# A change to a kernel

A Trainium2 kernel in raw Bass. Each change is traced through the code before it is run; then its result is given, and at the end why.

## The inputs

The reference program's inputs, by name, type and shape:

~~~text
x: float32 [4, 256, 256]
ctx_512: float32 [4, 256, 64]
mask_SxS2_bk1: bool [256, 256]
mask_BxS2_bf0: bool [4, 256]
L0_attn_wq: float32 [256, 2048]
L0_attn_wk: float32 [256, 512]
L0_attn_wv: float32 [256, 512]
L0_attn_wo: float32 [2048, 256]
L0_xattn_Wq: float32 [64, 64]
L0_xattn_bq: float32 [64]
L0_xattn_Wk: float32 [64, 64]
L0_xattn_bk: float32 [64]
L0_ffn_weight: float32 [256, 256]
L0_ffn_scale: float32 [256]
L0_ffn_expert_masks: float32 [32, 256, 256]
L0_ffn_router_w: float32 [32, 256]
~~~

## The kernel

This version passes the check below. Parts that the changes do not touch are left out, as marked.

~~~python
import concourse.bass as bass
from concourse import mybir
from contextlib import ExitStack
B, S, H = 4, 256, 256
NH, NG, D = 16, 4, 128
HG = NH // NG
CHUNK, NCH, TOPK = 32, 8, 4
E_N = 32
CTX = 64
P = 128
KC = H // P
TT = S // P
NT = B * TT
STEPS = NG * 2
NA = NT - TT
EXTRA = NA - 1
SEGS = EXTRA + E_N
ROW = 264
EPS = 1e-5
SCALE = float(D) ** -0.5
NEG = -1.0e30
MARK, PICKED = 2.0e38, 3.0e38
NCAND = NCH - 1
MARK0 = 400
USES = {0: ["K", "Q", "V0", "V1"], 1: ["Q"], 2: ["K", "Q"], 3: ["Q"],
        4: ["K", "Q"], 5: ["Q"], 6: ["K", "Q"], 7: ["Q"]}
USE0 = {l: sum(len(USES[m]) for m in range(l)) for l in range(9)}
ROPE0 = {l: sum(u in ("K", "Q") for m in range(l) for u in USES[m]) for l in range(9)}
N_USE, N_ROPE, PRE = USE0[8], ROPE0[8], 3
SLICES = ["K", "Q0", "V", "Q1", "O0", "Q2", "Q3", "O1", "O2", "O3"]
LATE_HI = {0: 6, 1: 7, 2: 8, 3: 9}
LATE_LO = {0: 5, 1: 6, 2: 7, 3: 8, 4: 9}
XN_UNIT = 2048.0
LAST = B - 1
RING = 22
LAST_POST = {0: 0, 1: 1, 2: 4, 3: 7}
AT_LOGITS, AT_COUNTS, AT_TABLES, AT_COLUMNS = 3, 4, 5, 6
HALVES = (4, 6)
STAGED_AT = {"product": 2, "x1": 5, "exp": 8, "std": 11, "rows": 16, "counts": 17}
MULTIPLIED_AT = {"product": 2, "rows": 11, "logits": 14, "counts": 15, "perm": 17}
EARLY_MASKS = 18
def program(nc, x, ctxT, smask, kmask, wq, wk, wv, wo, xw, ffw, ffscale, masks, tables, consts, causal, out, scratch):
    fp32, f32r, bf16, fp16 = mybir.dt.float32, mybir.dt.float32r, mybir.dt.bfloat16, mybir.dt.float16
    u32, i32, u8 = mybir.dt.uint32, mybir.dt.int32, mybir.dt.uint8
    ALU, ACT, AX = mybir.AluOpType, mybir.ActivationFunctionType, mybir.AxisListType
    with ExitStack() as ctx:
        def sb(name, shape, dt=fp32):
            return ctx.enter_context(nc.sbuf_tensor(name, shape, dt))
        def pb(name, shape, dt=fp32):
            return ctx.enter_context(nc.psum_tensor(name, shape, dt))
        def sem(name):
            return ctx.enter_context(nc.semaphore(name))
# ... lines 53 to 58 left out
        for i, name in enumerate(SLICES):
            raw[name] = exp_flat[:, i * 2048:(i + 1) * 2048].bitcast(fp32) if i < 8 else spill[:, (i - 8) * 1024:(i - 7) * 1024]
        w_hi = sb("w_hi", [P, len(SLICES), 1024], f32r)
        w_lo = sb("w_lo", [P, len(SLICES), 1024], f32r)
        rows = sb("rows", [P, NT, ROW])
        xscore = sb("xscore", [P, NT, ROW])
        xnrow = sb("xnrow", [P, TT, H])
        xnT_hi = sb("xnT_hi", [P, KC, S], f32r)
# ... lines 67 to 71 left out
        pp = sb("pp", [P, 4, 384])
        probs, pT = pp[:, 0:2], pp[:, 2:4]
        oT_hi = sb("oT_hi", [P, 2, S], f32r)
        oT_lo = sb("oT_lo", [P, 2, S], f32r)
# ... lines 76 to 111 left out
        last_i = sb("last_i", [P, E_N + 1], i32)
# ... lines 113 to 133 left out
        nm = [small[:, 4 * i:4 * i + 4] for i in range(2)]
        top = small[:, 408:424].rearrange("p (h n) -> p h n", h=2)
        sums = [small[:, 16 + 4 * i:20 + 4 * i] for i in range(2)]
# ... lines 137 to 156 left out
        sc = banks[:, 2:6]
# ... lines 158 to 165 left out
        w_hi_ready, w_lo_ready = sem("w_hi_ready"), sem("w_lo_ready")
# ... lines 167 to 170 left out
        scores_ready, row_min_ready, exp_ready, probs_ready = sem("scores_ready"), sem("row_min_ready"), sem("exp_ready"), sem("probs_ready")
        probsT_in_bank, probsT_ready = sem("probsT_in_bank"), sem("probsT_ready")
# ... lines 173 to 186 left out
        setup_by_pe, setup_by_act, setup_by_dve = sem("setup_by_pe"), sem("setup_by_act"), sem("setup_by_dve")
# ... lines 188 to 194 left out
        def use(b, l, name):
            return PRE + N_USE * b + USE0[l] + USES[l].index(name)
        def bank(l, name):
            return (PRE + USE0[l] + USES[l].index(name)) % 2
        def rope(b, l, name):
            return PRE + N_ROPE * b + ROPE0[l] + (0 if name == "K" or l % 2 else 1)
        def need(eng, s, n):
            if not isinstance(n, int) or n > 0:
                eng.wait_ge(s, n)
        def batches(eng, body):
            body(0, True, False)
            with eng.Fori(1, B - 1) as b:
                body(b, False, False)
            body(B - 1, False, True)
        def w(name, part):
            t = w_hi if part == 0 else w_lo
            return t[:, SLICES.index(name), :]
        PARTS = ((0, 0), (0, 1), (1, 0))
        def load_seg(engine, table, n, top):
            return nc.values_load_multi_w_load_instructions(
                seg_i[0:1, table, 0:n], engines=[engine], min_val=0, max_val=top,
                skip_runtime_bounds_check_because="a tile is a count of at most NA - 1 bounds, and an expert ends ahead of a bound below the rows' number")[1]
        def staged(j):
            return stage_x[j % RING]
        def copy_last_x(copy, kc, done):
            src = banks[:, last_bank[kc], :].rearrange("p (x t n) -> p t n x", x=2, t=TT)
            dst = last_x[:, kc, :].rearrange("p (t n x) -> p t n x", t=TT, x=2)[:, :, 0:P, :]
            copy(dst, src).then_inc(done, 1)
        block = ctx.enter_context(nc.Block())
        def read_back(eng, m):
            eng.dma_start(xscore[:, 2 * m:2 * m + 2, :], scratch[2 * m * P:2 * (m + 1) * P].rearrange("(i p) n -> p i n", p=P)).then_inc(back[m], 16)
        @block.sync
        def _(sp):
# ... lines 228 to 231 left out
            def load_w(i):
                sp.dma_start(raw[SLICES[i]], wsrc[SLICES[i]]).then_inc(weight_loaded[i], 16)
# ... lines 234 to 237 left out
            for i in range(2, len(SLICES)):
                load_w(i)
                if i == 3:
                    sp.dma_start(rows[:, TT:NT, 0:H], xr[:, TT:NT]).then_inc(x_rest_loaded, 16)
            sp.wait_ge(tl["scattered"], 16 * NA)
            for m in range(NA // 2):
                read_back(sp, m)
            sp.wait_ge(lb["summed"], 1)
            sp.dma_start(out[NA * P:NT * P].rearrange("(i p) n -> p i n", p=P), xscore[:, NA:NT, 0:H]).then_inc(lb["written"], 16)
            sp.wait_ge(lb["written"], 16)
        @block.gpsimd
        def _(pool):
            def inverse_std(mv_, rstd_, s_in, n, s_out, s_add):
                pool.wait_ge(s_in, n)
                nc.gpsimd.tensor_tensor(rstd_, mv_[:, :, 1], eps2, ALU.add).then_inc(s_add, 1)
                pool.wait_ge(s_add, n)
                nc.gpsimd.tensor_tensor(rstd_, rstd_, neg_half2, ALU.pow).then_inc(s_out, 1)
            def rotate(i, r, n_, width, dst):
                sw = swap[:, i % 2, 0:width, :]
                pool.wait_ge(proj_read_by_act, n_ + 1)
                nc.gpsimd.tensor_tensor(sw, sw, (sin_sb if width == 1 else sinq_sb)[:, :].unsqueeze(1).to_broadcast([P, width, S]), ALU.mult).then_inc(sin_part_ready, 1)
                pool.wait_ge(proj_read_by_dve, r + 1)
                pool.wait_ge(sin_part_ready, r + 1)
                nc.gpsimd.tensor_tensor(dst, dst, sw, ALU.add).then_inc(rotation_done, 1)
# ... lines 262 to 274 left out
            def load_masks(i):
                pool.wait_ge(w_lo_ready, i + 1)
                pool.dma_start(experts[:, 4 * i:4 * i + 4].rearrange("p e k o -> p (e k o)"),
                               masks[:, 4 * i * KC * H:4 * (i + 1) * KC * H]).then_inc(masks_loaded, 16)
            load_masks(0)
            load_masks(1)
            def body(b, first, last):
                for l in range(STEPS):
                    v = b * STEPS + l
                    if first and l in (3, 5, 7):
                        pool.wait_ge(masks_loaded, 16 * (l - 1))
                        load_masks(l - 1)
                        load_masks(l)
                    if not (last and l >= 6):
                        for name in USES[l]:
                            if name in ("K", "Q"):
                                r = rope(b, l, name)
                                i = PRE + ROPE0[l] + (0 if name == "K" or l % 2 else 1)
                                n_ = use(b, l, name)
                                if name == "K":
                                    g = (l // 2 + 1) % NG
                                    rotate(i, r, n_, 1, kt[:, g % 2:g % 2 + 1, 0:S])
                                else:
                                    if last and l == AT_COUNTS:
                                        scatters(0, NA // 2)
                                    rotate(i, r, n_, 2, qt[:, l % 2])
                                    if last and l == AT_COUNTS:
                                        scatters(NA // 2, NA)
                    if last and l == 2:
                        inverse_std(mv2, rstd2, stats2_ready, 2 * (b - 1) + 2, rstd2_ready, var_eps2_ready)
                    if l == 0:
                        pool.wait_ge(masks_loaded, 32 * (b + 1))
                    if first and l == 0:
                        pool.wait_ge(dve_ternary, 4)
                    e_ap = experts[:, bass.ds(b * STEPS + l, 1), :, :].rearrange("p a k o -> p (a k o)")
                    nc.gpsimd.tensor_tensor(e_ap, e_ap, tern_h[:, :], ALU.mult).then_inc(experts_ready, 1)
                    if l == 3 and not last:
                        inverse_std(mv, rstd, stats_ready, b + 2, rstd_ready, var_eps_ready)
                    if not first and l in ((1,) if last else (1, 4)):
                        inverse_std(mv2, rstd2, stats2_ready, 2 * (b - 1) + (1 if l == 1 else 2), rstd2_ready, var_eps2_ready)
                    if not first and not last and l == 2:
                        cross_scores(b - 1)
            def scatters(i0, i1):
                pool.wait_ge(tl["places"], 1)
                for i in range(i0, i1):
                    nc.gpsimd.indirect_dma_start(scratch, bass.IndirectOffsetOnAxis(slot_u[:, i:i + 1], 0),
                                                 rows[:, i, :], None).then_inc(tl["scattered"], 16)
            def normalise_pair(m):
                pool.wait_ge(back[m], 16)
                for i in (2 * m, 2 * m + 1):
                    n_ = nc.gpsimd.tensor_scalar(row_pairs[m][:, i % 2, :], xscore[:, i, 0:H], xscore[:, i, 260:261],
                                                 xscore[:, i, 259:260], ALU.mult, ALU.add)
                n_.then_inc(tl["normed"], 1)
            def cross_scores(p):
                pool.wait_ge(x1_normed, p + 1)
                if isinstance(p, int) and p == 0:
                    pool.wait_ge(setup_by_act, 8)
                nc.gpsimd.tensor_tensor(post[:, :, :], post[:, :, :], xscore[:, bass.ds(TT * p, TT), 0:S], ALU.mult).then_inc(cross_scored, 1)
                pool.wait_ge(cross_scored, 2 * p + 1)
                pool.wait_ge(mask_bias_ready, 2 * p + 2)
                nc.gpsimd.tensor_tensor(post[:, :, :], post[:, :, :], bias_x[:, :, :], ALU.add).then_inc(cross_scored, 1)
# ... lines 336 to 347 left out
        def _(act):
            act.dma_start(con_all[:, :], consts).then_inc(consts_loaded, 16)
            act.dma_start(xw_all[:, :], xw).then_inc(cross_loaded, 16)
            act.dma_start(ctx_sb, ctxT).then_inc(cross_loaded, 16)
            def split_hi(i):
                act.wait_ge(weight_loaded[i], 16)
                nc.scalar.activation(w_hi[:, i, :], raw[SLICES[i]], ACT.Copy).then_inc(w_hi_ready, 1)
            def copy_ot(dst, s_):
                nc.scalar.activation(dst, ot[:, :], ACT.Copy).then_inc(s_, 1)
            def halves(i, r, n_, bk, width):
                act.wait_ge(proj_filled, n_ + 1)
                need(act, rotation_done, r - 1)
                src = proj[:, bk, 0:width * S].rearrange("p (h s) -> p h s", h=width)
                nc.scalar.activation(swap[0:64, i % 2, 0:width, :], src[64:128], ACT.Copy)
                nc.scalar.activation(swap[64:128, i % 2, 0:width, :], src[0:64], ACT.Copy).then_inc(proj_read_by_act, 1)
            split_hi(0)
            act.wait_ge(xnT_in_bank, 1)
            copy_ot(xnT_hi[:, :, :].rearrange("p k s -> p (k s)"), xnT_hi_ready)
            split_hi(1)
            halves(0, 0, 0, 0, 1)
            split_hi(2)
            halves(1, 1, 1, 1, 2)
            halves(2, 2, 2, 0, 2)
            split_hi(3)
            spare = [sc[:, 2, :], sc[:, 3, :], y[:, :, :].rearrange("p t n -> p (t n)"), ot[:, :]]
            for i in range(4):
                act.wait_ge(setup_by_pe, i + 1)
                nc.scalar.activation(xqk[:, i % 2, (i // 2) * 512:(i // 2 + 1) * 512], spare[i][0:CTX, :], ACT.Identity,
                                     bias=xb_sb[:, i % 2:i % 2 + 1]).then_inc(setup_by_act, 1)
            for i in range(NT // 2):
                act.wait_ge(setup_by_pe, 5 + i)
                nc.scalar.activation(xscore[:, 2 * i:2 * i + 2, 0:S], spare[i].rearrange("p (t n) -> p t n", t=2), ACT.Copy,
                                     scale=CTX ** -0.5).then_inc(setup_by_act, 1)
                if i == 0:
                    split_hi(4)
            split_hi(5)
            def body(b, first, last):
                for l in range(STEPS):
                    v = b * STEPS + l
                    def swaps():
                        if not (last and l >= 6):
                            for name in USES[l]:
                                if name in ("K", "Q"):
                                    i = PRE + ROPE0[l] + (0 if name == "K" or l % 2 else 1)
                                    halves(i, rope(b, l, name), use(b, l, name), bank(l, name), 1 if name == "K" else 2)
                    if last and l == 2:
                        post_act(b - 1, 3)
                    if not first and not last and l == 7:
                        post_act(b - 1, 6)
                    swaps()
                    if last and l == AT_COLUMNS:
                        act.wait_ge(tl["expert_columns"], 1)
                        nc.scalar.activation(expT[:, 0:4 * P], proj[:, 0], ACT.Copy)
                        nc.scalar.activation(expT[:, 4 * P:NA * P], proj[:, 1, 0:(NA - 4) * P], ACT.Copy).then_inc(tl["expT"], 1)
                    if l == 5 and not last:
                        act.wait_ge(xnT_in_bank, b + 2)
                        nc.scalar.activation(xnT_hi[:, :, :].rearrange("p k s -> p (k s)"), proj[:, bank(6, "K"), :], ACT.Copy).then_inc(xnT_hi_ready, 1)
                    if not (first and l == 0):
                        act.wait_ge(probsT_in_bank, v)
                        need(act, product_in_bank, v - 1)
                        qq = (l - 1) % 2
                        nc.scalar.activation(pT[:, :, :], sc[:, 2 * qq:2 * qq + 2, 0:384], ACT.Copy).then_inc(probsT_ready, 1)
                    need(act, probsT_in_bank, v)
                    q = l % 2
                    for h in range(2):
                        act.wait_ge(row_min_ready, 2 * v + h + 1)
                        nc.scalar.activation(probs[:, h, 0:P], sc[:, 2 * q + h, 0:P], ACT.Exp, bias=nm[q][:, h:h + 1],
                                             scale=-1.0, accum_out=sums[q][:, h:h + 1])
                        last_i = nc.scalar.activation(probs[:, h, P:384], sc[:, 2 * q + h, P:384], ACT.Exp,
                                                      bias=nm[q][:, 2 + h:3 + h], scale=-1.0, accum_out=sums[q][:, 2 + h:3 + h])
                    last_i.then_inc(exp_ready, 1)
                    if last and l == AT_LOGITS:
                        post_act(b - 1, 6, proj[:, bank(4, "K"), :])
                    def product_hi():
                        act.wait_ge(product_in_bank, v)
                        need(act, output_added, v - 1)
                        copy_ot(oT_hi[:, :, :].rearrange("p k s -> p (k s)"), oT_hi_ready)
                    if not (first and l == 0):
                        product_hi()
                    act.wait_ge(recips_ready, v + 1)
                    for h in range(2):
                        nc.scalar.activation(probs[:, h, 0:P], probs[:, h, 0:P], ACT.Copy, scale=rsum[q][:, h:h + 1])
                        last_i = nc.scalar.activation(probs[:, h, P:384], probs[:, h, P:384], ACT.Copy, scale=rsum[q][:, 2 + h:3 + h])
                    last_i.then_inc(probs_ready, 1)
                    if first and l in LATE_HI:
                        split_hi(LATE_HI[l])
                    if l == 0:
                        for i, name in enumerate(("V0", "V1")):
                            act.wait_ge(proj_filled, use(b, 0, name) + 1)
                            nc.scalar.activation(values[:, i, :], proj[:, bank(0, name), :], ACT.Copy).then_inc(proj_read_by_act, 1)
                    if last and l == AT_LOGITS:
                        post_act(b - 1, 7)
                    if not first and not last and l != 6:
                        post_act(b - 1, l)
            def post_act(p, l, x2T=ot):
                if l == 3:
                    act.wait_ge(cross_max_ready, p + 1)
                    late = isinstance(p, int) and p >= B - 2
                    for t in range(TT):
                        i = nc.scalar.activation(post[:, t, :], post[:, t, :], ACT.Exp, bias=xnm[:, t:t + 1],
                                                 scale=rstd2[:, t:t + 1] if late else 1.0, accum_out=xsum[:, t:t + 1])
                    i.then_inc(cross_exp_ready, 1)
                if l == 6:
                    act.wait_ge(x2T_in_bank, p + 1)
                    nc.scalar.activation(post[:, :, :].rearrange("p k s -> p (k s)"), x2T[:, :], ACT.Copy).then_inc(x2T_ready, 1)
                if l == 7:
                    act.wait_ge(expert_ready, p + 1)
                    for t in range(TT):
                        i = nc.scalar.activation(logit[:, t, :], logit[:, t, :], ACT.Exp, bias=lnm[:, t:t + 1],
                                                 accum_out=lsum[:, t:t + 1])
                    i.then_inc(logit_exp_ready, 1)
            def sorted_hi(m):
                act.wait_ge(tl["transposed"], m + 1)
                nc.scalar.activation(sortedT[:, 0, :, 2 * m * P:2 * (m + 1) * P],
                                     banks[:, sort_bank[m], :].rearrange("p (k s) -> p k s", k=KC), ACT.Copy,
                                     scale=XN_UNIT).then_inc(tl["sortedT_hi"], 1)
            batches(act, body)
            V = B * STEPS
            sorted_hi(0)
            act.wait_ge(probsT_in_bank, V)
            act.wait_ge(product_in_bank, V - 1)
            nc.scalar.activation(pT[:, :, :], sc[:, 2:4, 0:384], ACT.Copy).then_inc(probsT_ready, 1)
            sorted_hi(1)
            sorted_hi(2)
# ... lines 472 to 475 left out
            post_act(LAST, 6)
            nc.scalar.activation(last_rows[:, :, 0, :], last_y[:, :, :], ACT.Copy, scale=XN_UNIT).then_inc(lb["rows_hi"], 1)
            post_act(LAST, 7)
            act.wait_ge(lb["x_in_bank"], 1)
# ... lines 480 to 484 left out
        def _(dve):
            def tt(out_, a, b_, op):
                return nc.vector.tensor_tensor(out_, a, b_, op)
            def carrier():
                dve.sem_inc(pace, 1)
            class Chain:
                def __init__(self, s, per):
                    self.s, self.per, self.base, self.n = s, per, 0, 0
                def at(self, base):
                    self.base, self.n = base, 0
                def count(self, ins):
                    self.n += 1
                    ins.then_inc(self.s, 1)
                def wait(self, carry=False):
                    dve.wait_ge(self.s, self.base + self.n)
                    if carry:
                        carrier()
                def __call__(self, ins, carry=False):
                    self.count(ins)
                    self.wait(carry)
            def split_lo(i):
                dve.wait_ge(w_hi_ready, i + 1)
                nc.vector.tensor_tensor(w_lo[:, i, :], raw[SLICES[i]], w_hi[:, i, :].bitcast(fp32), ALU.subtract).then_inc(w_lo_ready, 1)
            def row_stats(chain, src, bn_, mv_, done):
                carrier()
                for t in range(TT):
                    i = nc.vector.bn_stats(bn_[:, t, :], src[:, t, :])
                chain(i, carry=True)
                for t in range(TT):
                    i = nc.vector.bn_aggr(mv_[:, t, :], bn_[:, t, :])
                i.then_inc(done, 1)
            def row_apply(src, dst, mv_, rstd_, done):
                for t in range(TT):
                    i = nc.vector.tensor_scalar(dst[:, t, :], src[:, t, :], mv_[:, t, 0:1], rstd_[:, t:t + 1], ALU.subtract, ALU.mult)
                i.then_inc(done, 1)
            LN_N = 1
            ln = Chain(dve_norm, LN_N)
            def norm_stats(b):
                ln.at(b * LN_N)
                if isinstance(b, int) and b == 0:
                    dve.wait_ge(x0_loaded, 16)
                else:
                    dve.wait_ge(x_rest_loaded, 16)
                row_stats(ln, rows[:, bass.ds(TT * b, TT), 0:H], bn, mv, stats_ready)
            def norm_apply(b):
                need(dve, xnT_in_bank, b)
                dve.wait_ge(rstd_ready, b + 1)
                row_apply(rows[:, bass.ds(TT * b, TT), 0:H], xnrow, mv, rstd, normed_rows_ready)
            def xt_lo(bank_):
                return nc.vector.tensor_tensor(xnT_lo[:, :, :].rearrange("p k s -> p (k s)"), bank_,
                                               xnT_hi[:, :, :].rearrange("p k s -> p (k s)").bitcast(fp32), ALU.subtract).then_inc(xnT_lo_ready, 1)
            def times_cos(n_, bk, width, dst):
                dve.wait_ge(proj_read_by_act, n_ + 1)
                tt(dst, proj[:, bk, 0:width * S].rearrange("p (h s) -> p h s", h=width),
                   (cos_sb if width == 1 else cosq_sb)[:, :].unsqueeze(1).to_broadcast([P, width, S]), ALU.mult).then_inc(proj_read_by_dve, 1)
            def chunk_sums(g, r):
                dve.wait_ge(rotation_done, r + 1)
                nc.vector.tensor_reduce(kt[:, g % 2, S:S + NCH], kt[:, g % 2, 0:S].rearrange("p (n c) -> p n c", c=CHUNK),
                                        AX.X, ALU.add).then_inc(chunk_sums_ready, 1)
# ... lines 544 to 551 left out
            norm_apply(0)
            split_lo(0)
            dve.wait_ge(xnT_in_bank, 1)
            dve.wait_ge(xnT_hi_ready, 1)
            xt_lo(ot[:, :])
            split_lo(1)
            dve.wait_ge(tables_loaded, 16)
            dve.wait_ge(causal_loaded, 16)
            nc.vector.tensor_copy(id_bf[:, :], id_sb[:, :])
            nc.vector.tensor_copy(id_h[:, :], id_sb[:, :])
            nc.vector.tensor_copy(ct_bf[:, :, :].rearrange("p a b -> p (a b)"), ct_f).then_inc(setup_by_dve, 1)
            times_cos(0, 0, 1, kt[:, 0:1, 0:S])
            times_cos(1, 1, 2, qt[:, 0])
            chunk_sums(0, 0)
            times_cos(2, 0, 2, qt[:, 1])
            for i in range(2, 5):
                split_lo(i)
            def ternary():
                dve.wait_ge(ffn_loaded, 32)
                nc.vector.tensor_scalar(tern_flat, tern_flat, 2.0, 1.0, ALU.mult, ALU.min).then_inc(dve_ternary, 1)
                dve.wait_ge(dve_ternary, 1)
                nc.vector.tensor_scalar(tern_flat, tern_flat, -1.0, 12582912.0, ALU.max, ALU.add).then_inc(dve_ternary, 1)
                dve.wait_ge(dve_ternary, 2)
                nc.vector.tensor_scalar(tern_flat, tern_flat, 12582912.0, None, ALU.subtract).then_inc(dve_ternary, 1)
                dve.wait_ge(dve_ternary, 3)
                nc.vector.tensor_copy(tern_h[:, :], tern_flat).then_inc(dve_ternary, 1)
            SM_N, SM_0 = 4, 1
            sm = Chain(dve_softmax, SM_N)
            def softmax_max(v, l):
                q = l % 2
                s2 = sc[:, 2 * q:2 * q + 2, :]
                sm.at(v * SM_N + SM_0)
                dve.wait_ge(scores_ready, v + 1)
                sm.count(tt(gate[:, :, 0:NCAND], cand.unsqueeze(1).to_broadcast([P, 2, NCAND]), s2[:, :, 384:384 + NCAND], ALU.subtract))
                nc.vector.tensor_reduce(nm[q][:, 0:2], s2[:, :, 0:P], AX.X, ALU.min)
                sm.wait(carry=True)
                for h in range(2):
# ... lines 589 to 596 left out
                for h in range(2):
                    view = s2[:, h, P:384].rearrange("p (n c) -> p n c", c=CHUNK)
                    nc.vector.tensor_tensor_reduce(out=view, in0=view, in1=selb[:, h].unsqueeze(2).to_broadcast([P, NCH, CHUNK]),
                                                       scale=1.0, scalar=3.0e38, op0=ALU.add, op1=ALU.min, accum_out=nm[q][:, 2 + h:3 + h]).then_inc(row_min_ready, 1)
            def reciprocals(v, l):
                dve.wait_ge(exp_ready, v + 1)
                nc.vector.reciprocal(rsum[l % 2], sums[l % 2]).then_inc(recips_ready, 1)
            def ot_lo(v1):
                dve.wait_ge(oT_hi_ready, v1 + 1)
                tt(oT_lo[:, :, :].rearrange("p k s -> p (k s)"), ot[:, :], oT_hi[:, :, :].rearrange("p k s -> p (k s)").bitcast(fp32),
                   ALU.subtract).then_inc(oT_lo_ready, 1)
            def body(b, first, last):
                for l in range(STEPS):
# ... lines 610 to 623 left out
                    def cosines():
                        if not (last and l >= 6):
                            for name in USES[l]:
                                if name == "K":
                                    g = (l // 2 + 1) % NG
                                    times_cos(use(b, l, name), bank(l, name), 1, kt[:, g % 2:g % 2 + 1, 0:S])
                                if name == "Q":
                                    times_cos(use(b, l, name), bank(l, name), 2, qt[:, l % 2])
# ... lines 632 to 634 left out
                        dve.wait_ge(xnT_hi_ready, b + 2)
                        xt_lo(proj[:, bank(6, "K"), :])
                    cosines()
                    if last and l == 2:
                        post_dve(b - 1, 4)
                    reciprocals(v, l)
                    if last and l == 2:
                        second_stats(b - 1)
                    if not (first and l == 0):
                        ot_lo(v - 1)
                    if "K" in USES[l] and not (last and l >= 6):
                        chunk_sums((l // 2 + 1) % NG, rope(b, l, "K"))
                    if first and l == 0:
                        ternary()
                    if first and l in LATE_LO:
                        split_lo(LATE_LO[l])
                    if l == 4 and not last:
                        norm_apply(b + 1)
                    if not first and not last:
                        post_dve(b - 1, l)
                    if l == 3 and not last:
                        norm_stats(b + 1)
                    if last and l == 0:
                        post_dve(b - 1, 0)
                    if last and l == 1:
                        post_dve(b - 1, 1)
                        post_dve(b - 1, 2)
                        post_dve(b - 1, 3)
                    if last and l == AT_LOGITS:
                        take_logits(b - 1, proj[:, bank(4, "K"), :])
                        post_dve(b - 1, 7)
# ... lines 666 to 668 left out
            POST_N = 7
            pc = Chain(dve_post, POST_N)
            def top_weight(p):
                dve.wait_ge(logit_exp_ready, p + 1)
                nc.vector.tensor_scalar(lsum, lsum, XN_UNIT, None, ALU.mult).then_inc(unit_ready, 1)
                dve.wait_ge(unit_ready, p + 1)
                nc.vector.reciprocal(rows[:, bass.ds(TT * p, TT), 257:258].rearrange("p t a -> p (t a)"), lsum).then_inc(row_facts_ready, 1)
            def take_logits(p, bank_=ot):
                dve.wait_ge(logits_in_bank, p + 1)
                nc.vector.tensor_copy(logit, bank_[:, 0:TT * E_N].rearrange("p (t e) -> p t e", t=TT)).then_inc(logits_read, 1)
            def second_stats(p):
                dve.wait_ge(x2_ready, p + 1)
                row_stats(pc, rows[:, bass.ds(TT * p, TT), 0:H], bn2, mv2, stats2_ready)
            def post_dve(p, l):
# ... lines 683 to 700 left out
                if l == 2 and late:
# ... lines 702 to 708 left out
                    for t in range(TT):
                        i = nc.vector.tensor_tensor_reduce(out=post[:, t, :], in0=post[:, t, :], in1=bias_x[:, t, :], scale=1.0,
                                                           scalar=2 * NEG, op0=ALU.add, op1=ALU.max, accum_out=xmx[:, t:t + 1])
                    i.then_inc(cross_scored, 1)
                if l == 3:
                    dve.wait_ge(cross_scored, 2 * p + 2)
                    pc.at(base + 1)
                    if late:
                        pc.count(nc.vector.nop())
                        dve.wait_ge(rstd2_ready, 2 * p + 1)
                        nc.vector.scalar_tensor_tensor(xnm, xmx, -1.0, rstd2, ALU.mult, ALU.mult).then_inc(cross_max_ready, 1)
                    else:
                        pc(nc.vector.tensor_reduce(xmx, post[:, :, :], AX.X, ALU.max))
                        nc.vector.tensor_scalar(xnm, xmx, -1.0, None, ALU.mult).then_inc(cross_max_ready, 1)
# ... lines 723 to 760 left out
            def one_hot():
                tc.count(nc.vector.tensor_copy(rows[:, :, 258], token))
                tc.count(nc.vector.memset(rows[:, :, 261:264], 0.0))
                nc.vector.memset(tile_f[:, 0:1], 0.0)
                dve.wait_ge(expert_ready, B - 1)
                tt(oh3, rows[:, 0:NA, 256].unsqueeze(2).to_broadcast([P, NA, E_N]), iota_e.unsqueeze(1).to_broadcast([P, NA, E_N]),
                   ALU.is_equal).then_inc(tl["onehot"], 1)
# ... lines 768 to 794 left out
            def sorted_masks(j0, j1):
                dve.wait_ge(tl["expT"], 1)
                for j in range(j0, j1):
                    e = j - EXTRA
                    nc.vector.tensor_scalar(stage_m[:, j], expT[:, (j + 1) * P:(j + 2) * P] if e < 0 else expT[:, bass.ds(sorted_at[e], P)],
                                            edge_e[:, j:j + 1] if e < 0 else float(e), None, ALU.is_equal).then_inc(tl["masked"], 1)
            def sorted_lo(m):
                dve.wait_ge(tl["sortedT_hi"], m + 1)
                nc.vector.scalar_tensor_tensor(sortedT[:, 1, :, 2 * m * P:2 * (m + 1) * P],
                                               banks[:, sort_bank[m], :].rearrange("p (k s) -> p k s", k=KC), XN_UNIT,
                                               sortedT[:, 0, :, 2 * m * P:2 * (m + 1) * P],
                                               ALU.mult, ALU.subtract).then_inc(tl["sortedT"], 1)
            batches(dve, body)
            V = B * STEPS
            def stage(j):
                if j == 0:
                    dve.wait_ge(tl["masked"], SEGS)
                if j <= EXTRA:
                    dve.wait_ge(tl["sortedT"], (j + 1) // 2 + 1 if j < EXTRA else NA // 2)
                if j >= RING:
                    dve.wait_ge(tl["segment"], j - RING + 1)
                e = j - EXTRA
                src = sortedT[:, :, :, (j + 1) * P:(j + 2) * P] if e < 0 else sortedT[:, :, :, bass.ds(sorted_at[e], P)]
                tt(staged(j).rearrange("p x k n -> p (x k) n"), src.rearrange("p x k n -> p (x k) n"),
                   stage_m[:, j].unsqueeze(1).to_broadcast([P, 2 * KC, P]), ALU.mult).then_inc(tl["staged"], 1)
            def finish(i):
                if i == 0:
                    dve.wait_ge(tl["segment"], SEGS)
                nc.vector.scalar_tensor_tensor(weighted[:, i, :], sums_flat[:, i * H:(i + 1) * H], xscore[:, i, 257:258],
                                               fs_sb[:, :], ALU.mult, ALU.mult).then_inc(tl["scaled"], 1)
                dve.wait_ge(tl["scaled"], i + 1)
                tt(xscore[:, i, 0:H], weighted[:, i, :], xscore[:, i, 0:H], ALU.add).then_inc(tl["finished"], 1)
# ... lines 827 to 830 left out
            def stages(upto):
                while done[0] < upto:
                    stage(done[0])
                    done[0] += 1
# ... lines 835 to 871 left out
            lc(nc.vector.scalar_tensor_tensor(last_i[:, 1:E_N], last_ends[:, 0:E_N - 1], 2.0, last_start[:, 1:E_N], ALU.mult, ALU.add))
            nc.vector.tensor_copy(last_i[:, E_N:E_N + 1], last_edge).then_inc(lb["tables"], 1)
            dve.wait_ge(lb["x_in_bank"], 2)
            dve.wait_ge(lb["cleared"], 1)
# ... lines 876 to 894 left out
        def _(pe):
            mm = nc.tensor.matmul
            spare = [sc[:, 2, :], sc[:, 3, :], y[:, :, :].rearrange("p t n -> p (t n)"), ot[:, :]]
            def transposes(src, bank_):
                for t in range(TT):
                    for kc in range(KC):
                        i = nc.tensor.transpose(bank_[:, kc * S + t * P:kc * S + (t + 1) * P], src[:, t, kc * P:(kc + 1) * P], id_sb[:, :])
                return i
            def idle_products(n):
                for _ in range(n):
                    mm(y_flat, idle_bf[:, 0:P], idle_bf, start=True, stop=True)
# ... lines 906 to 911 left out
            def cross_queries():
                pe.wait_ge(cross_loaded, 32)
                for i in (0, 1, 2, 3):
                    if i == 3:
                        pe.wait_ge(xnT_lo_ready, 1)
                    mm(spare[i][0:CTX, :], xw_sb[:, i % 2, :], ctx_sb[:, (i // 2) * 512:(i // 2 + 1) * 512],
                       start=True, stop=True).then_inc(setup_by_pe, 1)
            def cross_products():
                for i in range(NT):
                    if i % 4 == 0:
                        pe.wait_ge(setup_by_act, 2 + i // 2)
                    bb, t = i // TT, i % TT
                    xs = mm(spare[i // 2][:, (i % 2) * S:(i % 2 + 1) * S], xqk[:, 0, bb * S + t * P:bb * S + (t + 1) * P],
                            xqk[:, 1, bb * S:(bb + 1) * S], start=True, stop=True)
                    if i % 2:
                        xs.then_inc(setup_by_pe, 1)
            def dve_seen(n_, b, l, name):
                if isinstance(n_, int) and n_ < PRE:
                    return n_ - 1
                before = [u for m in range(l + 1) for u in USES[m]][:USE0[l] + USES[l].index(name)]
                if not before:
                    return PRE + N_ROPE * b - 1
                return PRE + N_ROPE * b + sum(u in ("K", "Q") for u in before[:-1])
            def project(name, b, l, n_, bk, g):
# ... lines 936 to 942 left out
                elif name == "Q":
                    for h in range(2):
                        hh = 2 * (l % 2) + h
                        for n, (a, c) in enumerate(PARTS):
                            for kc in range(KC):
                                i = mm(proj[:, bk, h * S:(h + 1) * S], w(f"Q{g}", a)[:, kc * 512 + hh * D:kc * 512 + (hh + 1) * D],
                                       (xnT_hi if c == 0 else xnT_lo)[:, kc, :], start=(n + kc == 0), stop=(n == 2 and kc == KC - 1))
                else:
                    t = int(name[1])
                    for n, (a, c) in enumerate(PARTS):
                        for kc in range(KC):
                            i = mm(proj[:, bk, :], (xnT_hi if c == 0 else xnT_lo)[:, kc, t * P:(t + 1) * P],
                                   w("V", a)[:, kc * 512:(kc + 1) * 512], start=(n + kc == 0), stop=(n == 2 and kc == KC - 1))
                i.then_inc(proj_filled, 1)
            def scores(v, l):
                q, g = l % 2, l // 2
                need(pe, probsT_ready, v - 1)
                for h in range(2):
                    bk = sc[:, 2 * q + h, :]
                    mm(bk[:, 0:P], qt[:, q, h, 0:P], kt[:, g % 2, 0:P], start=True, stop=False)
                    mm(bk[:, 0:P], id_bf[:, :], cau_bf[:, :], start=False, stop=True)
                    mm(bk[:, P:P + S + NCH], qt[:, q, h, P:S], kt[:, g % 2, :], start=True, stop=False)
                    i = mm(bk[:, S:S + P], id_bf[:, :], cau_bf[:, :], start=False, stop=True)
                i.then_inc(scores_ready, 1)
            def transpose_probs(v, q):
                pe.wait_ge(probs_ready, v + 1)
                for h in range(2):
                    for n in range(3):
                        i = nc.tensor.transpose(sc[:, 2 * q + h, n * P:(n + 1) * P], probs[:, h, n * P:(n + 1) * P], id_sb[:, :])
                i.then_inc(probsT_in_bank, 1)
            def weigh(v, g):
                pe.wait_ge(probsT_ready, v + 1)
                need(pe, oT_hi_ready, v)
                need(pe, oT_lo_ready, v)
                for h in range(2):
                    mm(ot[:, h * S:(h + 1) * S], values[:, 0, g * D:(g + 1) * D], pT[:, h, 0:S], start=True, stop=False)
                    i = mm(ot[:, h * S + P:(h + 1) * S], values[:, 1, g * D:(g + 1) * D], pT[:, h, S:384], start=False, stop=True)
                i.then_inc(product_in_bank, 1)
            def output(v, l):
                pe.wait_ge(oT_hi_ready, v + 1)
                pe.wait_ge(oT_lo_ready, v + 1)
                for h in range(2):
                    hh = 2 * (l % 2) + h
                    for t in range(TT):
                        for n, (a, c) in enumerate(PARTS):
                            i = mm(y[:, t, :], (oT_hi, oT_lo)[a][:, h, t * P:(t + 1) * P], w(f"O{l // 2}", c)[:, hh * H:(hh + 1) * H],
                                   start=(l == 0 and h == 0 and t == 0 and n == 0), stop=(l == 7 and h == 1 and n == 2), skip_group_check=True)
                i.then_inc(output_added, 1)
# ... lines 991 to 997 left out
            def body(b, first, last):
                for l in range(STEPS):
                    v = b * STEPS + l
                    def projections():
                        if last and l >= 6:
                            return
                        for name in USES[l]:
                            if name[0] == "V":
                                continue
                            g = ((l + 2) // 2) % NG
                            if first:
                                pe.wait_ge(w_lo_ready, SLICES.index(f"Q{g}") + 1)
                            project(name, b, l, use(b, l, name), bank(l, name), g)
                    if first and l < 2:
                        pe.wait_ge(rotation_done, 2 + l)
                    else:
                        lv = (l - 2) % STEPS
                        pe.wait_ge(rotation_done, rope(b if l >= 2 else b - 1, lv, "Q") + 1)
                    pe.wait_ge(chunk_sums_ready, NG * b + l // 2 + 1)
                    if first and l == 0:
                        pe.wait_ge(setup_by_dve, 2)
                    if first and l == 1:
                        pe.wait_ge(setup_by_act, 8)
                    scores(v, l)
                    if first and l == 0:
                        cross_products()
                    if last and l == AT_COUNTS:
                        pe.wait_ge(logits_read, b + 1)
                    if last and l == AT_COLUMNS:
                        sort_columns()
                    if not first and not last and l == 7:
                        post_pe(b - 1, 6, v - 1)
                    if l == 6 and not last:
                        pe.wait_ge(xnT_hi_ready, b + 2)
                        pe.wait_ge(xnT_lo_ready, b + 2)
                    projections()
                    if last and l == AT_COUNTS:
                        sort_counts(v - 1)
# ... lines 1036 to 1047 left out
                        pe.wait_ge(proj_read_by_dve, dve_seen(use(b, 4, "K"), b, 4, "K"))
                        transposes(post, proj[:, bank(4, "K"), :]).then_inc(x2T_in_bank, 1)
                    if not (first and l < 2):
                        if first and l % 2 == 0:
                            pe.wait_ge(w_lo_ready, SLICES.index(f"O{(l - 2) // 2}") + 1)
                        if l == 2:
                            need(pe, x1_ready, b)
                        output(v - 2, (l - 2) % STEPS)
                    if not (first and l == 0):
                        if not first and not last and l == 7:
                            pe.wait_ge(logits_read, b + 1)
                        if last and l == AT_COUNTS:
                            pe.wait_ge(tl["ranked"], 1)
                        if l == 1:
                            pe.wait_ge(proj_read_by_act, use(b, 0, "V1") + 1)
                        weigh(v - 1, ((l - 1) % STEPS) // 2)
                    if last and l == AT_LOGITS:
                        pe.wait_ge(x2T_ready, b)
                        token_logits(proj[:, bank(4, "K"), :])
                    if last and l == 7:
                        for m in range(NA // 2):
                            transpose_sorted(m)
                    if first and l == 7:
                        pe.wait_ge(w_lo_ready, len(SLICES))
                    if l == 0:
                        if first:
                            pe.wait_ge(w_lo_ready, 3)
                        for name in ("V0", "V1"):
                            project(name, b, 0, use(b, 0, name), bank(0, name), 0)
            def post_pe(p, l, v):
                if l == 6:
                    pe.wait_ge(x2_normed, p + 1)
                    pe.wait_ge(oT_hi_ready, v)
                    pe.wait_ge(oT_lo_ready, v)
                    transposes(post, ot).then_inc(x2T_in_bank, 1)
                if l == 7:
                    pe.wait_ge(x2T_ready, p + 1)
                    pe.wait_ge(oT_hi_ready, v)
                    pe.wait_ge(oT_lo_ready, v)
                    token_logits(ot)
            def token_logits(bank_):
                for t in range(TT):
                    for kc in range(KC):
                        i = mm(bank_[:, t * E_N:(t + 1) * E_N], post[:, kc, t * P:(t + 1) * P], rw_sb[:, kc, :], start=(kc == 0), stop=(kc == KC - 1))
                i.then_inc(logits_in_bank, 1)
            def sort_counts(v):
                n = NA * E_N
                pe.wait_ge(tl["onehot"], 1)
                pe.wait_ge(oT_hi_ready, v)
                pe.wait_ge(oT_lo_ready, v)
                mm(ot[:, 0:n], tri_bf[:, 1], oh, start=True, stop=True)
                mm(ot[:, n:2 * n], tri_bf[:, 0], oh, start=True, stop=True).then_inc(tl["counts"], 1)
            def sort_columns():
                pe.wait_ge(tl["row_experts"], 1)
                pe.wait_ge(proj_read_by_act, PRE + N_USE * LAST + USE0[6])
                pe.wait_ge(proj_read_by_dve, PRE + N_ROPE * LAST + ROPE0[6])
                for i in range(NA):
                    e_ = mm(proj[:, i // 4, (i % 4) * P:(i % 4 + 1) * P], exp_q[:, i:i + 1].to_broadcast([P, P]), id_sb[:, :], start=True, stop=True)
                e_.then_inc(tl["expert_columns"], 1)
            def transpose_sorted(m):
                pe.wait_ge(tl["normed"], m + 1)
                if m == 0:
                    pe.wait_ge(tl["expT"], 1)
                for i in (2 * m, 2 * m + 1):
                    for kc in range(KC):
                        t_ = nc.tensor.transpose(banks[:, sort_bank[m], (kc * 2 + i % 2) * P:(kc * 2 + i % 2 + 1) * P],
                                                 row_pairs[m][:, i % 2, kc * P:(kc + 1) * P], id_sb[:, :])
                t_.then_inc(tl["transposed"], 1)
            batches(pe, body)
            V = B * STEPS
# ... lines 1118 to 1128 left out
            def multiply(j):
                pe.wait_ge(tl["staged"], j + 1)
                e = j - EXTRA
                for part in range(2):
                    for kc in range(KC):
                        i = mm(sums_flat[:, (j + 1) * H:(j + 2) * H] if e < 0 else sums_flat[:, bass.ds(out_at[e], H)], staged(j)[:, part, kc, :],
                               experts[:, bass.ds(extra_e[j], 1), kc, :].rearrange("p a n -> p (a n)") if e < 0 else experts[:, e, kc, :],
                               start=False, stop=False, skip_group_check=True)
                i.then_inc(tl["segment"], 1)
            done = [0]
            def multiplies(upto):
                while done[0] < min(upto, SEGS):
                    multiply(done[0])
                    done[0] += 1
# ... lines 1143 to 1169 left out
            def load_last(a, b, top):
                return nc.values_load_multi_w_load_instructions(
                    last_i[0:1, a:b], engines=[mybir.EngineType.PE], min_val=0, max_val=top,
                    skip_runtime_bounds_check_because="a start is below the rows' number, and an expert ends ahead of a bound below it")[1]
# ... lines 1174 to 1176 left out
            def last_segment(at, weights, mark):
                for o in range(2):
                    to = banks[:, HALVES[o]:HALVES[o] + 2, :].rearrange("p b n -> p (b n)")
                    for kc in range(KC):
                        i = mm(window(to, at), weights(kc, o), window(last_x[:, kc, :], at), start=(kc == 0), stop=(kc == KC - 1), skip_group_check=True)
                    if mark:
                        i.then_inc(lb["half_done"], 1)
            def window(flat, at):
                return flat[:, at:at + 2 * P] if isinstance(at, int) else flat[:, bass.ds(at, 2 * P)]
# ... lines 1186 to 1207 left out
def kernel(x, ctx_512, mask_SxS2_bk1, mask_BxS2_bf0, L0_attn_wq, L0_attn_wk, L0_attn_wv, L0_attn_wo, L0_xattn_Wq,
# ... lines 1209 to 1212 left out
    def lay(a):
        return np.ascontiguousarray(a)
# ... lines 1215 to 1226 left out
    def by_slices(a, cols):
        return lay(a.reshape(KC, P, -1, cols).transpose(1, 2, 0, 3).reshape(P, -1))
# ... lines 1229 to 1249 left out
    for name, a in arrays.items():
        feeds[f"in_{name}_dram"] = a
        args.append(nc.dram_tensor(f"in_{name}_dram", a.shape, mybir.dt.from_np(a.dtype), kind="ExternalInput").ap())
    out = nc.dram_tensor("out_0_dram", (B * S, H), mybir.dt.float32, kind="ExternalOutput").ap()
    scratch = nc.dram_tensor("scratch_rows", (B * S, ROW), mybir.dt.float32, kind="Internal").ap()
# ... lines 1255 to 1258 left out
~~~

## The check

Each version is built for the chip and then run in the instruction-level simulator with its race detector on. The run must end, and the outputs must be finite and agree with the reference within bounds. A version can fail by a data race, a semaphore race, a deadlock, NaN or inf, wrong values, a read of memory that it has not written, or a refusal by the build. The simulator fills memory that was never written with NaN and refuses most reads of bytes that still belong to an earlier tile. The race detector takes semaphore waits and drains, with what follows from them, as order. Queue order serves between TensorE's matmuls and transposes, except in the row-tile case below; on another engine it does not order a compute instruction's write after an earlier compute instruction's read, whatever the distance. It also counts as data races, when nothing orders them, two engines on one PSUM bank and 32-partition quadrant, reads included; two matmuls from different row tiles of one tiling mode into one bank and quadrant; and two Pool instructions in which different Q7 cores both read or both write the same 16 partitions, the cores being counted from each operand's start partition. A wait on an engine's compute instruction covers its earlier compute instructions. Most reads of SBUF or PSUM bytes last written under another tensor's name are refused, padding included.

## Change 1, to the kernel above

~~~diff
--- before.py
+++ after.py
@@ -28,8 +28,8 @@
 ROPE0 = {l: sum(u in ("K", "Q") for m in range(l) for u in USES[m]) for l in range(9)}
 N_USE, N_ROPE, PRE = USE0[8], ROPE0[8], 3
 SLICES = ["K", "Q0", "V", "Q1", "O0", "Q2", "Q3", "O1", "O2", "O3"]
-LATE_HI = {0: 6, 1: 7, 2: 8, 3: 9}
-LATE_LO = {0: 5, 1: 6, 2: 7, 3: 8, 4: 9}
+LATE_HI = {0: (4, 5, 6), 1: (7,), 2: (8,), 3: (9,)}
+LATE_LO = {0: (4, 5), 1: (6,), 2: (7,), 3: (8,), 4: (9,)}
 XN_UNIT = 2048.0
 LAST = B - 1
 RING = 22
@@ -374,16 +374,23 @@
                 act.wait_ge(setup_by_pe, i + 1)
                 nc.scalar.activation(xqk[:, i % 2, (i // 2) * 512:(i // 2 + 1) * 512], spare[i][0:CTX, :], ACT.Identity,
                                      bias=xb_sb[:, i % 2:i % 2 + 1]).then_inc(setup_by_act, 1)
-            for i in range(NT // 2):
+            def cross_copy(i):
                 act.wait_ge(setup_by_pe, 5 + i)
                 nc.scalar.activation(xscore[:, 2 * i:2 * i + 2, 0:S], spare[i].rearrange("p (t n) -> p t n", t=2), ACT.Copy,
                                      scale=CTX ** -0.5).then_inc(setup_by_act, 1)
-                if i == 0:
-                    split_hi(4)
-            split_hi(5)
+            cross_copy(0)
             def body(b, first, last):
                 for l in range(STEPS):
                     v = b * STEPS + l
+                    q = l % 2
+                    def exponentials():
+                        for h in range(2):
+                            act.wait_ge(row_min_ready, 2 * v + h + 1)
+                            nc.scalar.activation(probs[:, h, 0:P], sc[:, 2 * q + h, 0:P], ACT.Exp, bias=nm[q][:, h:h + 1],
+                                                 scale=-1.0, accum_out=sums[q][:, h:h + 1])
+                            last_i = nc.scalar.activation(probs[:, h, P:384], sc[:, 2 * q + h, P:384], ACT.Exp,
+                                                          bias=nm[q][:, 2 + h:3 + h], scale=-1.0, accum_out=sums[q][:, 2 + h:3 + h])
+                        last_i.then_inc(exp_ready, 1)
                     def swaps():
                         if not (last and l >= 6):
                             for name in USES[l]:
@@ -394,7 +401,14 @@
                         post_act(b - 1, 3)
                     if not first and not last and l == 7:
                         post_act(b - 1, 6)
-                    swaps()
+                    if first and l == 0:
+                        exponentials()
+                        cross_copy(1)
+                        swaps()
+                        cross_copy(2)
+                        cross_copy(3)
+                    else:
+                        swaps()
                     if last and l == AT_COLUMNS:
                         act.wait_ge(tl["expert_columns"], 1)
                         nc.scalar.activation(expT[:, 0:4 * P], proj[:, 0], ACT.Copy)
@@ -407,15 +421,9 @@
                         need(act, product_in_bank, v - 1)
                         qq = (l - 1) % 2
                         nc.scalar.activation(pT[:, :, :], sc[:, 2 * qq:2 * qq + 2, 0:384], ACT.Copy).then_inc(probsT_ready, 1)
-                    need(act, probsT_in_bank, v)
-                    q = l % 2
-                    for h in range(2):
-                        act.wait_ge(row_min_ready, 2 * v + h + 1)
-                        nc.scalar.activation(probs[:, h, 0:P], sc[:, 2 * q + h, 0:P], ACT.Exp, bias=nm[q][:, h:h + 1],
-                                             scale=-1.0, accum_out=sums[q][:, h:h + 1])
-                        last_i = nc.scalar.activation(probs[:, h, P:384], sc[:, 2 * q + h, P:384], ACT.Exp,
-                                                      bias=nm[q][:, 2 + h:3 + h], scale=-1.0, accum_out=sums[q][:, 2 + h:3 + h])
-                    last_i.then_inc(exp_ready, 1)
+                    if not (first and l == 0):
+                        need(act, probsT_in_bank, v)
+                        exponentials()
                     if last and l == AT_LOGITS:
                         post_act(b - 1, 6, proj[:, bank(4, "K"), :])
                     def product_hi():
@@ -430,7 +438,8 @@
                         last_i = nc.scalar.activation(probs[:, h, P:384], probs[:, h, P:384], ACT.Copy, scale=rsum[q][:, 2 + h:3 + h])
                     last_i.then_inc(probs_ready, 1)
                     if first and l in LATE_HI:
-                        split_hi(LATE_HI[l])
+                        for i in LATE_HI[l]:
+                            split_hi(i)
                     if l == 0:
                         for i, name in enumerate(("V0", "V1")):
                             act.wait_ge(proj_filled, use(b, 0, name) + 1)
@@ -564,7 +573,7 @@
             times_cos(1, 1, 2, qt[:, 0])
             chunk_sums(0, 0)
             times_cos(2, 0, 2, qt[:, 1])
-            for i in range(2, 5):
+            for i in range(2, 4):
                 split_lo(i)
             def ternary():
                 dve.wait_ge(ffn_loaded, 32)
@@ -647,7 +656,8 @@
                     if first and l == 0:
                         ternary()
                     if first and l in LATE_LO:
-                        split_lo(LATE_LO[l])
+                        for i in LATE_LO[l]:
+                            split_lo(i)
                     if l == 4 and not last:
                         norm_apply(b + 1)
                     if not first and not last:
@@ -1017,7 +1027,7 @@
                     if first and l == 0:
                         pe.wait_ge(setup_by_dve, 2)
                     if first and l == 1:
-                        pe.wait_ge(setup_by_act, 8)
+                        pe.wait_ge(setup_by_act, 6)
                     scores(v, l)
                     if first and l == 0:
                         cross_products()
@@ -1060,6 +1070,8 @@
                             pe.wait_ge(tl["ranked"], 1)
                         if l == 1:
                             pe.wait_ge(proj_read_by_act, use(b, 0, "V1") + 1)
+                        if first and l == 1:
+                            pe.wait_ge(setup_by_act, 8)
                         weigh(v - 1, ((l - 1) % STEPS) // 2)
                     if last and l == AT_LOGITS:
                         pe.wait_ge(x2T_ready, b)
~~~

### Trace

1. Hunks in order.
 a. `LATE_HI`/`LATE_LO` become tuples: slices 4, 5 join l=0 in both.
 b. ACT set-up: the four-copy loop becomes `cross_copy(i)`; only copy 0 stays before the body, and `split_hi(4)`, `split_hi(5)` leave the set-up. `exponentials()` becomes a function (probs, sums, sc, `row_min_ready`, `exp_ready`).
 c. ACT l=0 of the first batch: exponentials, copy 1, swaps, copies 2 and 3.
 d. The old exponential block is kept under `not (first and l == 0)`.
 e. ACT loops `split_hi` over a tuple.
 f. DVE set-up: `split_lo` only for 2 and 3.
 g. DVE loops `split_lo` over a tuple.
 h. PE before `scores(1)`: `setup_by_act` 8 becomes 6.
 i. PE before `weigh(0)`: new wait on `setup_by_act` 8.

2. Python names. `exponentials` binds its own `last_i`; the normalising loop still assigns `last_i` in `body` before `.then_inc(probs_ready, 1)`. `q` is assigned at the top of each l, before the closure runs and before `sums[q]`, `rsum[q]`. The closures are called in the same trip, so `v` and `q` are current. `for i in LATE_HI[l]` rebinds a body-level `i` that `swaps` does not use, since `swaps` assigns its own. The inner `cross_copy(1)` sees `spare`, defined above. Closed.

3. Split counts. `split_hi(i)` runs 0, 1, 2, 3 in set-up, then 4, 5, 6 at l=0, 7 at l=1, 8, 9: ten in index order. `split_lo` runs 0, 1, then 2, 3, then 4, 5 at l=0, 6 at l=1, 7, 8, 9: also in order. So `dve.wait_ge(w_hi_ready, i + 1)` still names the right slice. PE consumers:
 - l=0 and l=1 project Q1 (index 3), wanting `w_lo_ready` 4, given in set-up.
 - l=2 projects Q2 (index 5), wanting 6, given at DVE l=0.
 - the output at l=2 uses O0 (index 4), wanting 5, given at DVE l=0.
 - l=4 wants Q3 at 7 (DVE l=1) and O1 at 8 (DVE l=2).
 - `load_masks(0)`, `(1)` want 1 and 2; l=3 wants 3 and 4; l=5 wants 5 and 6; l=7 wants 7 and 8. All are met by earlier DVE steps.
 The masks overwrite `raw` (same `exp_flat` ranges of 2048 half words) only after `split_lo` of that index. Closed.

4. Can the l=0 ACT order hang? ACT first needs `cross_copy(0)`: `setup_by_pe` 5, from `cross_products` i=1, which PE issues after `scores(0)`. `scores(0)` needs `rotation_done` 2, `chunk_sums_ready` 1 and `setup_by_dve` 2. Rotations 0 and 1 rest on `halves(0)`, `halves(1)` and the matching `times_cos`, all in set-up. One of the two `setup_by_dve` increments is in an omitted line, and the change moves no printed provider of either. `cross_products` asks `setup_by_act` 2 at i=0 and 4 at i=4; the four xqk activations give 4 before `cross_copy(0)`. So all eight products can issue without any cross copy: i=0..3 go to sc banks 2 and 3, i=4..7 to y and ot, each already read by its xqk activation.

5. Then `exponentials()` waits `row_min_ready` 1 and 2. Those come from `softmax_max(0)`, which waits `scores_ready` 1. Where is it called on DVE? The call itself lies in omitted lines, but `cosines()` through `reciprocals(v, l)` are printed with only last-batch work between. As `reciprocals` waits `exp_ready`, which follows row minima, the call must precede `cosines()`. That matters: `cosines` waits `proj_read_by_act` 4 and 5, which ACT's swaps now give only after the exponentials. No cycle arises, since softmax comes first.

6. After that, `cross_copy(1)` wants `setup_by_pe` 6, given. Swaps want `proj_filled` 4 (K, use 3) and 5 (Q, use 4); PE issues `projections()` after `cross_products`. `halves` also wants `rotation_done` 2 for r=3 and 3 for r=4; rotation 2 rests on set-up `halves(2)` and `times_cos(2…)`. Part of `project`'s waits is omitted; the printed readers of the earlier uses are all in set-up. Copies 2 and 3 want `setup_by_pe` 7 and 8, given before the projections. ACT then waits `recips_ready` 1: DVE passes cosines (swaps done), sees `exp_ready` 1 and gives it. DVE's `split_lo(4)` and `(5)` wait for ACT's `split_hi` after the normalisation, which needs only the reciprocal already issued. `chunk_sums` before them needs rotation r=3, from Pool, which needs swaps and cosines. Pool's `dve_ternary` 4 comes ahead of the late splits. No cycle.

7. The weakened wait: does 6 cover `scores(1)`? It writes sc banks 2 and 3, `spare[0]` and `spare[1]`. Counts on `setup_by_act`: xqk 1..4, copy 0 gives 5, copy 1 gives 6. Single engine, increments in order, so 6 means both banks are read. DVE's `softmax_max(1)` on these banks follows `scores_ready`, hence also follows 6. Closed.

8. `spare[2]` is y and `spare[3]` is ot. Copies 2 and 3 now may run while `scores(1)` runs, in other banks. First printed later writer of ot: `weigh(0)` at l=1, now behind `setup_by_act` 8. First of y: `output(0)` at l=2, later in PE's order than that wait, so it is covered too. `idle_products` also writes y; its calls are in omitted lines. PE at l=1 waits for 8 before `weigh(0)`; ACT gives 8 at its l=0 without needing anything from PE's l=1. No hang.

9. Moved-up writes: could exponentials overwrite bytes the cross products still read? They write `pp[:, 0:2]` and sums in `small`. xqk's declaration is omitted, but it spans 2 x 1024 columns, more than `pp`'s 1536, and it appears under its own name. Swaps, kt and qt writes follow `proj_filled` 4, which PE completes after every cross product, so those are ordered. `scores(0)` reads `qt[:, 0]`; the l=0 cosines rewrite it, again after `proj_filled` 5. Closed on printed lines.

10. xscore: copies 1 to 3 land later. Its first printed reader is Pool `cross_scores`, which for p=0 waits `setup_by_act` 8 itself. p=1 and later on Pool follow; the last batch's DVE part is in omitted lines, but far later than DVE work resting on PE's wait for 8. Closed.

11. Values of the exponentials: `probs` at v=0 had `need(act, probsT_in_bank, 0)`, a no-op, so dropping it loses nothing. At v≥1 the need and order are kept, with pT copied first as before. `Exp` and `Copy` operands are unchanged and legal on ScalarE with PSUM input.

12. Weighing: no fault on the printed lines. The riskiest access is the late ACT read of ot by `cross_copy(3)` against `weigh(0)`, closed by `pe.wait_ge(setup_by_act, 8)` ahead of it; y is covered by the same wait. Residual doubt lies in omitted calls of `idle_products` and omitted buffer aliasing. The forecast is a pass.

Verdict before the run: it passes the check (chance of passing: 88 in 100).

### Result

The version passed the check.

## Why change 1 passed

A near version failed with a data race:

~~~text
RaceCondition: Single-core race (core 0)
READ(w_hi) without proper synchronization with prior op WRITE(w_hi) which is Activation instruction #36, but this READ is only synchronized with Activation instructions through #35.
Prior Instruction I-611 : ACT Activation wait:S[weight_loaded4]>=16 out=[dt.float32r@w_hi_set+4096:[[10240, 128], [1, 1024]]] in=[dt.float32@experts_set+4096:[[8192, 128], [1, 1024]], 0, 1, 0] func=ActivationFunctionType.Copy  update:S[w_hi_ready]++1
[cut]
~~~

From that version to this one:

~~~diff
--- before.py
+++ after.py
@@ -29,5 +29,5 @@
 N_USE, N_ROPE, PRE = USE0[8], ROPE0[8], 3
 SLICES = ["K", "Q0", "V", "Q1", "O0", "Q2", "Q3", "O1", "O2", "O3"]
-LATE_HI = {0: 6, 1: 7, 2: 8, 3: 9}
+LATE_HI = {0: (4, 5, 6), 1: (7,), 2: (8,), 3: (9,)}
 LATE_LO = {0: (4, 5), 1: (6,), 2: (7,), 3: (8,), 4: (9,)}
 XN_UNIT = 2048.0
@@ -439,8 +439,6 @@
                     last_i.then_inc(probs_ready, 1)
                     if first and l in LATE_HI:
-                        split_hi(LATE_HI[l])
-                    if first and l == 0:
-                        split_hi(4)
-                        split_hi(5)
+                        for i in LATE_HI[l]:
+                            split_hi(i)
                     if l == 0:
                         for i, name in enumerate(("V0", "V1")):
~~~

The easiest place to break was the count on `w_hi_ready`. It says how many slices are split, not which, and `split_lo(i)` trusts `dve.wait_ge(w_hi_ready, i + 1)`. That holds only if ScalarE splits in index order. Here set-up gives 0, 1, 2, 3, and `LATE_HI = {0: (4, 5, 6), 1: (7,), 2: (8,), 3: (9,)}` continues in order, so 5 means slice 4 is written. In the kernel before the change, `split_hi(4)` and `split_hi(5)` stood in the set-up, ahead of slice 6.

The near version ran `split_hi(LATE_HI[l])` (slice 6) first, then 4 and 5. Slice 6 then brought the count to 5, and `split_lo(4)` could read slice 4 unwritten. The message fits: Activation #36 waits on `weight_loaded4` and writes at `w_hi_set+4096`, which is 4 × 1024, slice 4; the read is synchronised only through #35, likely slice 6's split. The part of the message shown does not name the reader; likely it is DVE's `split_lo(4)`. The rule comes from the code's count and from the message.

The other moved work is held too: 6 on `setup_by_act` covers the bank reads ahead of `scores(1)`, and `pe.wait_ge(setup_by_act, 8)` stands ahead of `weigh(0)`.

On a chip. No chip run of this version is shown, and a pass in the simulator leaves that open.

The trace in hindsight. The forecast was right. Step 3 decided it: it ran the splits in index order and matched `w_hi_ready` to each slice, the point on which the near version failed.

Step 1a is false: "slices 4, 5 join l=0 in both". In `LATE_LO`, slice 5 was already at l=0, so only 4 joins; in `LATE_HI` both join 6.

Steps 4, 5 and 6 leaned on left-out lines for `setup_by_dve`, the `softmax_max` call and `project`'s waits. Step 9 guessed from size that xqk and `pp` are apart. Step 10 is wrong to rest on the wait inside `cross_scores`: the printed call for p=0 is `cross_scores(b - 1)` in the `eng.Fori(1, B - 1)` loop, where `p` is a loop value and not a Python int, so `isinstance(p, int) and p == 0` should not hold there; the order is already given by Pool's earlier wait on `proj_read_by_act` in `rotate` at l=1 of the first batch, which ScalarE meets only after copy 3. The pass settles, for the simulator, the doubts over `idle_products` and aliasing. Step 12 named the ot read as riskiest; the near run shows the slice order as another live risk.

To carry over. When producer calls that share one counting semaphore are moved, list their new issue order and check that each consumer's count still stands for the slice it reads.
